# A change to a kernel

A Trainium2 kernel in raw Bass. Each change is traced through the code before it is run; then its result is given, and at the end why.

## The inputs

The reference program's inputs, by name, type and shape:

~~~text
x: float32 [6250, 128]
src: int32 [106250]
dst: int32 [106250]
edge_attr_16: float32 [106250, 16]
edge_attr_3: float32 [106250, 3]
edge_weight: float32 [106250]
edge_weight1: float32 [106250, 1]
L0_gnn_Wq: float32 [128, 128]
L0_gnn_bq: float32 [128]
L0_gnn_Wk: float32 [128, 128]
L0_gnn_bk: float32 [128]
L0_gnn_Wv: float32 [128, 128]
L0_gnn_bv: float32 [128]
L0_gnn_We1: float32 [128, 1]
L0_gnn_be1: float32 [128]
L0_gnn_We2: float32 [8, 128]
L0_gnn_be2: float32 [8]
L0_gnn_Wo: float32 [128, 128]
L0_gnn_bo: float32 [128]
L0_gnn_ln_g: float32 [128]
L0_gnn_ln_b: float32 [128]
L1_gnn_W_l: float32 [128, 128]
L1_gnn_b_l: float32 [128]
L1_gnn_W_r: float32 [128, 128]
L1_gnn_b_r: float32 [128]
L1_gnn_att: float32 [4, 32]
L1_gnn_bias: float32 [128]
L2_gnn_W: float32 [128, 128]
L2_gnn_att_src: float32 [128]
L2_gnn_att_dst: float32 [128]
L2_gnn_bias: float32 [128]
L2_gnn_gamma: float32 [128]
L2_gnn_beta: float32 [128]
L3_gnn_Wr0: float32 [128, 128]
L3_gnn_br0: float32 [128]
L3_gnn_Ws0: float32 [128, 128]
L3_gnn_Wr1: float32 [128, 128]
L3_gnn_br1: float32 [128]
L3_gnn_Ws1: float32 [128, 128]
~~~

## The kernel

This version passes the check below. Parts that the changes do not touch are left out, as marked.

~~~python
from contextlib import ExitStack, contextmanager
import concourse.bass as bass
from concourse import mybir
P = 128
N = 6250
E = 106250
D = 128
NB = 50
NP = NB * P
G = 7
R = 126
W = G * P
T = R * G
EP = T * P
SLOTS = 3
CB = 5
NC = NB // CB
assert EP >= E + N and NP >= N + P and R % SLOTS == 0 and R % 2 == 0 and NC * CB == NB and NC % 2 == 0
H0, H1 = 8, 4
HB = 50
# ... lines 21 to 30 left out
class Stage:
# ... lines 32 to 39 left out
    def ps(self, name, shape, dt=F32):
        return self.stack.enter_context(self.nc.psum_tensor(f"{self.name}_ps_{name}", shape, dt))
# ... lines 42 to 44 left out
        st = Stage(nc, name, stack)
# ... lines 46 to 55 left out
def pipelined(eng, rounds, slots, prepare, finish):
    def steps(i, more):
        for s in range(slots):
            if s + 1 < slots:
                prepare(i, s + 1)
            elif more:
                prepare(i + 1, 0)
            finish(i, s)
    prepare(0, 0)
    with eng.Fori(0, rounds - 1) as i:
        steps(i, True)
    steps(rounds - 1, False)
# ... lines 68 to 72 left out
def group(col, gi, width=1):
    return col[:, bass.ds(gi * (G * width), G * width)]
class Order:
    def __init__(self, nc, name, keep):
# ... lines 77 to 79 left out
        self.rel_rows = nc.dram_tensor(f"rel_rows_{name}", [R, 8, P], BF16).ap()
# ... lines 81 to 85 left out
        self.weight = sb("weight", [P, T])
# ... lines 87 to 90 left out
def constants(nc, keep, orders):
# ... lines 92 to 95 left out
    c.ident, c.ident_bf = sb("ident", [P, P]), sb("ident_bf", [P, P], BF16)
    c.lane, c.column = sb("lane", [P, 1]), sb("column", [P, P])
    c.before, c.after = sb("before", [P, P]), sb("after", [P, P])
    c.ones = sb("ones", [P, P])
    c.minus_pick = sb("minus_pick", [8, G, P], BF16)
    with stage(nc, "constants") as st:
        pick = st.sb("pick", [8, G, P])
        made, ones_ready, ident_ready, pick_ready, bf_ready = (
            st.sem(n) for n in ("made", "ones", "ident", "pick_ready", "bf"))
        with nc.Block() as block:
            @block.gpsimd
            def _(pool):
                pool.memset(c.ident[:], 0.0).then_inc(ident_ready, 1)
                pool.wait_ge(ident_ready, 1)
                pool.affine_select(out=c.ident[:], in_=c.ident[:], compare_op=ALU.not_equal, fill=1.0, base=0,
# ... lines 111 to 131 left out
            def _(dve):
                dve.wait_ge(ident_ready, 2)
                dve.wait_ge(made, 4)
                dve.tensor_copy(c.ident_bf[:], c.ident[:]).then_inc(bf_ready, 1)
# ... lines 136 to 141 left out
def sort_edges(nc, c, o, key_d, other_d, weight_d, real_d, counts, counted_before, count_next=None):
    with stage(nc, f"load_{o.name}") as st:
        key, other = st.sb("key", [P, T], I32), st.sb("other", [P, T], I32)
        weight, real = st.sb("weight", [P, T]), st.sb("real", [P, T])
# ... lines 146 to 155 left out
        ps_counts, ps_sums = st.ps("counts", [P, 512]), st.ps("sums", [P, 512])
# ... lines 157 to 159 left out
        with nc.Block() as block:
            @block.sync
            def _(sp):
                for buf, src in ((key, key_d), (other, other_d), (weight, weight_d), (real, real_d)):
# ... lines 164 to 166 left out
            def _(act):
                act.wait_ge(loaded, 64)
                for f, buf in enumerate((key, other, weight, real)):
                    act.copy(pay[:, :, f], buf[:]).then_inc(paid, 1)
                act.wait_ge(paid, 4)
                if not counted_before:
                    act.wait_ge(counted, 1)
                    act.copy(counts[:], ps_counts[:, 0:HB]).then_inc(copied, 1)
                    act.wait_ge(copied, 1)
            @block.vector
            def _(dve):
# ... lines 178 to 192 left out
                if not counted_before:
                    dve.sem_inc(hot_used, 2)
                    with dve.Fori(0, R // 2) as i:
# ... lines 196 to 209 left out
            def _(pe):
                pe.wait_ge(cleared, 1)
                pe.matmul(ps_counts[:, 0:HB], zero[:], zero[:, 0:HB], start=True, stop=True, skip_group_check=True)
                if not counted_before:
                    with pe.Fori(0, R // 2) as i:
                        for s in range(2):
                            gi = 2 * i + s
                            pe.wait_ge(hot_ready, 2 * gi + 2)
                            for j in range(G):
                                mm = pe.matmul(ps_counts[:, 0:HB], one_lo[:, s, :, j], one_hi[:, s, :, j],
                                               start=False, stop=True, skip_group_check=True)
                            mm.then_inc(hot_used, 1)
# ... lines 222 to 231 left out
        ps_lo, ps_key = st.ps("lo", [P, 8, P]), st.ps("key", [P, 8, P])
        ps_run, ps_look = st.ps("run", [P, 512]), st.ps("look", [P, G, 64])
# ... lines 234 to 242 left out
        with nc.Block() as block:
            @block.tensor
            def _(pe):
                def spread_keys(i, s):
                    gi = 2 * i + s
                    pe.wait_ge(keys_read, gi + 1)
                    for j in range(G):
                        col = bass.ds(gi * G + j, 1)
# ... lines 251 to 254 left out
                        mm = pe.matmul(ps_key[:, j, :], b, c.ident_bf[:], start=False, stop=True)
                    mm.then_inc(spread, 1)
# ... lines 257 to 275 left out
                pe.matmul(ps_run[:, 0:HB], c.ident[:], first[:], start=True, stop=True,
                          skip_group_check=True).then_inc(ran, 1)
                pipelined(pe, R // 2, 2, spread_keys, look_up)
            @block.scalar
            def _(act):
                with act.Fori(0, R // 2) as i:
                    for s in range(2):
                        gi = 2 * i + s
                        act.wait_ge(slot_free, gi + 1)
                        act.copy(pay_slot[:, s].rearrange("p g f -> p (g f)"),
                                 group(pay[:].rearrange("p t f -> p (t f)"), gi, 4)).then_inc(staged, 1)
                        for j in range(G):
                            k = (s * G + j) % 2
                            act.wait_ge(ran, gi * G + (j + 1))
                            act.copy(running[:, k, :], ps_run[:, 0:HB]).then_inc(snapped, 1)
            @block.vector
            def _(dve):
                def compare(i, s):
# ... lines 294 to 306 left out
                    for j in range(G):
                        dve.scalar_tensor_tensor(same[:, j, :], ps_key[:, j, :], pay[:, bass.ds(gi * G + j, 1), 0],
# ... lines 309 to 325 left out
                pipelined(dve, R // 2, 2, compare, place)
# ... lines 327 to 330 left out
            def _(pool):
                with pool.Fori(0, R // 2) as i:
                    for s in range(2):
# ... lines 334 to 337 left out
                        for j in range(G):
                            pool.indirect_dma_start(
                                o.payload, bass.IndirectOffsetOnAxis(ap=at_i[:, s, j:j + 1].bitcast(U32), axis=0),
                                pay_slot[:, s, j, :], None).then_inc(scattered[s], 16)
            @block.sync
            def _(sp):
                sp.sem_inc(slot_free, 2)
                with sp.Fori(0, R // 2) as i:
# ... lines 346 to 348 left out
    with stage(nc, f"rows_{o.name}") as st:
# ... lines 350 to 355 left out
        loaded, steps, based, based2, turned = (st.sem(n) for n in ("loaded", "steps", "based", "based2", "turned"))
        edge_keys = o.payload.rearrange("(r w) f -> r w f", w=W)
        ps_flag = st.ps("flag", [P, 2, P])
        with nc.Block() as block:
# ... lines 360 to 377 left out
            def _(dve):
# ... lines 379 to 388 left out
                link(dve.tensor_tensor(rel[:].rearrange("r (g e) -> r g e", e=P),
                                       key[:].rearrange("r (g e) -> r g e", e=P), over_tiles(firsts, P), ALU.subtract))
                link(dve.tensor_copy(rel_ones[:, 0:G, :], rel[:].rearrange("r (g e) -> r g e", e=P)))
                link(dve.tensor_tensor(o.start[:, 1:W], key[:, 1:W], key[:, 0:W - 1], ALU.not_equal))
                link(dve.tensor_tensor(o.start[:, 0:1], key[:, 0:1], last_key[0:R, :], ALU.not_equal))
                link(dve.tensor_tensor(o.end[:, 0:W - 1], key[:, 1:W], key[:, 0:W - 1], ALU.not_equal))
                link(dve.tensor_tensor(o.end[:, W - 1:W], key[:, W - 1:W], next_key[0:R, :], ALU.not_equal))
                link(dve.tensor_reduce(flag[:, 0:1], o.start[:], AX.X, ALU.max))
                link(dve.tensor_reduce(flag[:, 1:2], o.end[:], AX.X, ALU.max))
                dve.wait_ge(turned, 1)
                link(dve.tensor_copy(o.has_start[:], ps_flag[0:1, 0, 0:R]))
                link(dve.tensor_copy(o.has_end[:], ps_flag[0:1, 1, 0:R]))
            @block.tensor
            def _(pe):
                pe.wait_ge(steps, 14)
                pe.transpose(ps_flag[0:1, 0, 0:R], flag[:, 0:1], c.ident[0:R, 0:R])
                pe.transpose(ps_flag[0:1, 1, 0:R], flag[:, 1:2], c.ident[0:R, 0:R]).then_inc(turned, 1)
        rows_to_columns(nc, c, f"turn_{o.name}", [
            (rows[:, :, 1], [o.other[:, 0:T]]), (rel[:], [o.rel[:], o.rel_bf[:]]), (rows[:, :, 2], [o.weight[:]])])
        if o.real is not None:
            with stage(nc, f"real_{o.name}") as st2:
                done = st2.sem("done")
                with nc.Block() as block:
                    @block.vector
                    def _(dve):
                        dve.tensor_copy(o.real[:], rows[:, :, 3]).then_inc(done, 1)
                        dve.tensor_copy(o.length[:], rows[:, :, 2]).then_inc(done, 1)
                        dve.wait_ge(done, 2)
def rows_to_columns(nc, c, name, pairs):
    with stage(nc, name) as st:
        ps = st.ps("turn", [P, 2, 8, P])
        turned, copied = st.sem("turned"), st.sem("copied")
        with nc.Block() as block:
            @block.tensor
            def _(pe):
                done = 0
                for n, (row, cols) in enumerate(pairs):
                    if n >= 2:
                        pe.wait_ge(copied, sum(len(x) for _, x in pairs[:n - 1]))
                    for g in range(G):
                        mm = pe.transpose(ps[:, n % 2, g, 0:R], row[:, g * P:(g + 1) * P], c.ident[0:R, 0:R])
                    mm.then_inc(turned, 1)
            @block.scalar
            def _(act):
                for n, (row, cols) in enumerate(pairs):
                    act.wait_ge(turned, n + 1)
                    for col in cols:
                        act.copy(col.rearrange("p (r g) -> p g r", g=G),
                                 ps[:, n % 2, 0:G, 0:R]).then_inc(copied, 1)
                act.wait_ge(copied, sum(len(x) for _, x in pairs))
def load_weights(nc, name, loads):
    with stage(nc, name) as st:
        loaded = st.sem("loaded")
        with nc.Block() as block:
            @block.sync
            def _(sp):
                with nc.allow_non_contiguous_dma(reason="vectors across partitions, once"):
                    for dst, src in loads:
                        sp.dma_start(dst, src).then_inc(loaded, 16)
                sp.wait_ge(loaded, 16 * len(loads))
def spread_row(vec, n):
    return vec.rearrange("(o n) -> o n", o=1).to_broadcast([P, n])
def transpose_weights(nc, c, name, pairs):
    with stage(nc, name) as st:
        ps = st.ps("turn", [P, len(pairs), 512])
        turned, copied = st.sem("turned"), st.sem("copied")
        with nc.Block() as block:
            @block.tensor
            def _(pe):
                for n, (dst, src) in enumerate(pairs):
                    k, m = src.shape
                    pe.transpose(ps[0:m, n, 0:k], src, c.ident[0:k, 0:k]).then_inc(turned, 1)
            @block.vector
            def _(dve):
                for n, (dst, src) in enumerate(pairs):
                    k, m = src.shape
                    dve.wait_ge(turned, n + 1)
                    dve.tensor_copy(dst, ps[0:m, n, 0:k]).then_inc(copied, 1)
                dve.wait_ge(copied, len(pairs))
def node_tables(nc, c, name, x, weight, bias, out_w, tables, dots=None):
    with stage(nc, name) as st:
        xs, xt, y = st.sb("xs", [P, 2, CB, D]), st.sb("xt", [P, 2, CB, D]), st.sb("y", [P, 2, CB, out_w])
        prod, dot = st.sb("prod", [P, CB, D]), st.sb("dot", [P, 2, CB])
        ps_t, ps_y = st.ps("t", [P, 8, P]), st.ps("y", [P, CB, 512])
        xs_ready, turned, xt_ready, multiplied, y_ready, dot_ready, slot_free = (
            st.sem(n) for n in ("xs_ready", "turned", "xt_ready", "multiplied", "y_ready", "dot_ready", "slot_free"))
        stored = [st.sem(f"stored{s}") for s in range(2)]
        n_st = len(tables) + (dots is not None)
# ... lines 477 to 504 stand in the diff
                with dve.Fori(0, NC // 2) as i:
                    for s in range(2):
                        n = 2 * i + s
                        dve.wait_ge(multiplied, n + 3)
                        dve.wait_ge(slot_free, n + 1)
                        if bias is None:
                            dve.tensor_copy(y[:, s], ps_y[:, :, 0:out_w]).then_inc(y_ready, 1)
                        else:
                            dve.tensor_tensor(y[:, s], ps_y[:, :, 0:out_w], per_tile(bias, CB), ALU.add).then_inc(y_ready, 1)
                        if dots is not None:
                            dve.wait_ge(y_ready, n + 2)
                            dve.tensor_tensor(prod[:], y[:, s, :, 0:D], per_tile(dots[0], CB),
                                              ALU.mult).then_inc(dot_ready, 1)
                            dve.wait_ge(dot_ready, 2 * n + 1)
                            dve.tensor_reduce(dot[:, s], prod[:], AX.X, ALU.add).then_inc(dot_ready, 1)
            @block.sync
            def _(sp):
                sp.sem_inc(slot_free, 2)
                with sp.Fori(0, NC // 2) as i:
                    for s in range(2):
                        n = 2 * i + s
                        sp.wait_ge(y_ready, n + 2)
                        if dots is not None:
                            sp.wait_ge(dot_ready, 2 * n + 2)
                        for table, c0, w in tables:
                            sp.dma_start(table[bass.ds(n * (CB * P), CB * P), :].rearrange("(q p) d -> p q d", p=P),
                                         y[:, s, :, c0:c0 + w]).then_inc(stored[s], 16)
                        if dots is not None:
                            with nc.allow_non_contiguous_dma(reason="one value per node"):
                                sp.dma_start(dots[1][bass.ds(n * (CB * P), CB * P), :].rearrange("(q p) o -> p (q o)", p=P),
                                             dot[:, s]).then_inc(stored[s], 16)
                    for s in range(2):
                        sp.wait_ge(stored[s], (16 * n_st) * (i + 1))
                        sp.sem_inc(slot_free, 1)
def edge_scores(nc, c, o, name, table, table_w, window, window_w, spill, spill_at, scores, heads, mode, k):
    with stage(nc, name) as st:
        idx = st.sb("idx", [P, SLOTS, G], I32)
        rel = st.sb("rel", [P, SLOTS, G], BF16)
        rows = st.sb("rows", [P, SLOTS, G, table_w])
        win = st.sb("win", [P, SLOTS, G, window_w])
        hot_t = st.sb("hot_t", [P, SLOTS, G, P])
        prod, act_m = st.sb("prod", [P, G, D]), st.sb("act_m", [P, G, D])
        red = st.sb("red", [P, G * heads])
        ps_rel, ps_x = st.ps("rel", [P, 8, P]), st.ps("x", [P, 8, P])
        (idx_staged, rel_staged, spread, hot_ready, expanded, consumed, reduced, scored, spill_done, pool_go, multiplied,
         leaked) = (
            st.sem(n) for n in ("idx_staged", "rel_staged", "spread", "hot_ready", "expanded", "consumed", "reduced",
                                "scored", "spill_done", "pool_go", "multiplied", "leaked"))
        gathered, win_loaded, spilled = ([st.sem(f"{n}{s}") for s in range(SLOTS)]
                                         for n in ("gathered", "win_loaded", "spilled"))
        bias_mode = mode == "dot"
        if bias_mode:
            length = st.sb("length", [P, SLOTS, G])
            hidden, warm = st.sb("hidden", [P, G, P]), st.sb("warm", [P, 1])
            warmed = st.sem("warmed")
            ps_len, ps_bias = st.ps("len", [P, 8, P]), st.ps("bias", [P, G, H0])
            len_staged, len_spread, hid_ready, biased = (
                st.sem(n) for n in ("len_staged", "len_spread", "hid_ready", "biased"))
        with nc.Block() as block:
            @block.scalar
            def _(act):
                def columns_and_windows(i, s):
                    gi = SLOTS * i + s
                    act.wait_ge(consumed, gi + 1)
                    act.copy(rel[:, s], group(o.rel_bf, gi)).then_inc(rel_staged, 1)
                    if bias_mode:
                        act.copy(length[:, s], group(o.weight, gi)).then_inc(len_staged, 1)
                    _, base = nc.values_load_multi_w_load_instructions(
                        o.base[0:1, bass.ds(gi * 8, 8)], engines=[act.engine], min_val=0, max_val=N,
                        skip_runtime_bounds_check_because="keys are node numbers")
                    with nc.allow_non_contiguous_dma(reason="a row of one value per node"):
                        for j in range(G):
                            act.dma_start(win[:, s, j, :], window[bass.ds(base[j], P), :]).then_inc(win_loaded[s], 16)
                def hidden_layer(i, s):
                    gi = SLOTS * i + s
                    if bias_mode:
                        act.wait_ge(len_spread, gi + 1)
                        act.wait_ge(biased, gi + 1)
                        act.activation(hidden[:], ps_len[:, 0:G, :], ACT.Silu, bias=k["be1"],
                                       scale=k["we1"]).then_inc(hid_ready, 1)
# ... lines 585 to 588 left out
                pipelined(act, R // SLOTS, SLOTS, columns_and_windows, hidden_layer)
            @block.gpsimd
            def _(pool):
                with pool.Fori(0, R // SLOTS) as i:
                    for s in range(SLOTS):
# ... lines 594 to 598 left out
                        for j in range(G):
                            pool.indirect_dma_start(
                                rows[:, s, j, :], None, table,
                                bass.IndirectOffsetOnAxis(ap=idx[:, s, j:j + 1].bitcast(U32), axis=0)
                            ).then_inc(gathered[s], 16)
            @block.sync
            def _(sp):
                sp.sem_inc(spill_done, SLOTS)
                with sp.Fori(0, R // SLOTS) as i:
                    for s in range(SLOTS):
                        gi = SLOTS * i + s
                        sp.wait_ge(gathered[s], (16 * G) * (i + 1))
                        sp.dma_start(spill[bass.ds(gi * P, P), :].rearrange("p (g d) -> p g d", g=G),
# ... lines 612 to 618 left out
            def _(pe):
                def spread_columns(i, s):
# ... lines 621 to 623 left out
                    for j in range(G):
                        mm = pe.matmul(ps_rel[:, j, :], rel[:, s, j:j + 1].to_broadcast([P, P]), c.ident_bf[:],
                                       start=True, stop=True)
                    mm.then_inc(spread, 1)
                    if bias_mode:
                        pe.wait_ge(len_staged, gi + 1)
                        pe.wait_ge(hid_ready, gi + 1)
                        for j in range(G):
                            mm = pe.matmul(ps_len[:, j, :], length[:, s, j:j + 1].to_broadcast([P, P]), c.ident[:],
                                           start=True, stop=True)
                        mm.then_inc(len_spread, 1)
                def expand_windows(i, s):
# ... lines 636 to 639 left out
                    for j in range(G):
                        mm = pe.matmul(ps_x[:, j, 0:window_w], hot_t[:, s, j, :], win[:, s, j, :], start=True, stop=True)
                    mm.then_inc(expanded, 1)
                    if bias_mode:
                        pe.wait_ge(hid_ready, gi + 2)
                        pe.wait_ge(scored, gi + 1)
                        for j in range(G):
                            mm = pe.matmul(ps_bias[:, j, :], hidden[:, j, :], k["we2t"], start=True, stop=True)
                        mm.then_inc(biased, 1)
                if bias_mode:
                    pe.sem_inc(biased, 1)
                pipelined(pe, R // SLOTS, SLOTS, spread_columns, expand_windows)
            @block.vector
            def _(dve):
# ... lines 654 to 658 left out
                def score(i, s):
# ... lines 660 to 664 left out
                    out = scores[:, bass.ds(gi * (G * heads), G * heads)]
# ... lines 666 to 675 left out
                    elif mode == "gat2":
# ... lines 677 to 680 left out
                        dve.tensor_tensor(prod[:], act_m[:], per_tile(k["att"]), ALU.mult).then_inc(multiplied, 1)
                        dve.wait_ge(multiplied, gi + 1)
                        dve.tensor_reduce(out, prod[:].rearrange("p g (h d) -> p (g h) d", h=heads),
                                          AX.X, ALU.add).then_inc(scored, 1)
                    else:
                        dve.tensor_tensor(prod[:], rows[:, s], per_tile(k["att"]), ALU.mult).then_inc(multiplied, 1)
                        dve.wait_ge(multiplied, gi + 1)
# ... lines 688 to 698 left out
                pipelined(dve, R // SLOTS, SLOTS, one_hot, score)
                dve.wait_ge(scored, R + 1)
def weighted_sum(nc, c, o, name, acc, alpha, heads, spill=None, table=None):
    with stage(nc, name) as st:
# ... lines 703 to 705 left out
        ps_sum = st.ps("sum", [P, SLOTS, 8, P])
# ... lines 707 to 712 left out
        if spill is not None:
            ps_diff = st.ps("diff", [P, 8, P])
# ... lines 715 to 718 left out
        def messages(eng, i, s):
            w = alpha[:, bass.ds((SLOTS * i + s) * (G * heads), G * heads)]
# ... lines 721 to 723 left out
        with nc.Block() as block:
            if spill is not None:
                @block.sync
                def _(sp):
                    with sp.Fori(0, R // SLOTS) as i:
                        for s in range(SLOTS):
                            sp.wait_ge(differed[s], i + 1)
                            sp.dma_start(rel_rows[:, s, :], o.rel_rows[bass.ds(SLOTS * i + s, 1)]
                                         .rearrange("r g e -> (r g) e")).then_inc(rel_loaded[s], 16)
                            sp.wait_ge(ready[s], i + 1)
                            sp.dma_start(rows[:, s].rearrange("p g d -> p (g d)"),
                                         spill[bass.ds((SLOTS * i + s) * P, P), :]).then_inc(loaded[s], 16)
                @block.gpsimd
                def _(pool):
                    for s in range(SLOTS):
                        pool.sem_inc(ready[s], 1)
                    with pool.Fori(0, R // SLOTS) as i:
# ... lines 741 to 748 left out
                def _(act):
                    with act.Fori(0, R // SLOTS) as i:
# ... lines 751 to 758 left out
            else:
                @block.scalar
                def _(act):
                    with act.Fori(0, R // SLOTS) as i:
                        for s in range(SLOTS):
                            act.wait_ge(ready[s], i + 1)
                            act.copy(idx[:, s], group(o.other, SLOTS * i + s)).then_inc(idx_staged[s], 1)
                @block.gpsimd
                def _(pool):
                    with pool.Fori(0, R // SLOTS) as i:
                        for s in range(SLOTS):
                            pool.wait_ge(idx_staged[s], i + 1)
                            pool.sem_inc(pool_go, 1)
                            for j in range(G):
                                pool.indirect_dma_start(
                                    rows[:, s, j, :], None, table,
                                    bass.IndirectOffsetOnAxis(ap=idx[:, s, j:j + 1].bitcast(U32), axis=0)
                                ).then_inc(loaded[s], 16)
            @block.vector
            def _(dve):
# ... lines 779 to 783 left out
                def first_keys(gi, groups):
                    _, base = nc.values_load_multi_w_load_instructions(
                        o.base[0:1, bass.ds(gi * 8, groups * 8)], engines=[dve.engine], min_val=0, max_val=N,
                        skip_runtime_bounds_check_because="keys are node numbers")
                    return base
                def add(i, s, base=None):
                    base = base or first_keys(SLOTS * i + s, 1)
                    dve.wait_ge(summed[s], i + 2)
                    for j in range(G):
                        at = parts[j % 2][:, bass.ds(base[j], P)]
# ... lines 794 to 802 left out
                if spill is None:
                    for s in range(SLOTS):
                        dve.sem_inc(ready[s], 1)
                    pipelined(dve, R // SLOTS, SLOTS, gathered_messages, add)
                else:
                    with dve.Fori(0, R // SLOTS) as i:
# ... lines 809 to 816 left out
            def _(pe):
                def differences(i, s):
# ... lines 819 to 821 left out
                    for g0, g1 in ((0, 4), (4, G)):
                        mm = pe.matmul(ps_diff[:, g0:g1, :], rel_rows[:, s, :], c.minus_pick[:, g0:g1, :],
                                       start=True, stop=True)
                    mm.then_inc(differed[s], 1)
                def sums(i, s):
# ... lines 827 to 830 left out
                    for j in range(G):
                        mm = pe.matmul(ps_sum[:, s, j, :], msg[:, s, j, :], hot[:, s, j, :], start=True, stop=True)
                    mm.then_inc(summed[s], 1)
                for s in range(SLOTS):
                    pe.sem_inc(summed[s], 1)
                if spill is None:
                    with pe.Fori(0, R // SLOTS) as i:
                        for s in range(SLOTS):
                            sums(i, s)
                else:
# ... lines 841 to 843 left out
                    pipelined(pe, R // SLOTS, SLOTS, differences, sums)
def segment_softmax(nc, c, o, name, scores, heads, first, spare):
    with stage(nc, name) as st:
# ... lines 847 to 857 left out
        ps_row, ps_col, ps_turn = st.ps("row", [P, 512]), st.ps("col", [P, 512]), st.ps("turn", [P, 2, 8, P])
        ps_flags = [ps_row[0:heads, n * P:n * P + R] for n in (2, 3)]
        (steps, turned, copied, flags_spread, last_ready, row_turned, row_ready, col_turned, exp_in, exp_out, max_in, max_t,
         diag_ready, max_all, inverse_ready, scaled, back, out) = (
            st.sem(n) for n in ("steps", "turned", "copied", "flags_spread", "last_ready", "row_turned", "row_ready",
# ... lines 863 to 866 left out
        with nc.Block() as block:
            @block.tensor
            def _(pe):
                for to, flag in zip(ps_flags, (o.has_start, o.has_end)):
                    pe.matmul(to, c.ones[0:1, 0:heads], flag[:], start=True, stop=True).then_inc(flags_spread, 1)
                for h in range(heads):
                    if h >= 2:
                        pe.wait_ge(copied, h - 1)
                    for t in range(G):
                        mm = pe.transpose(ps_turn[0:R, h % 2, t, :], cols[:, t, h, :], c.ident[:])
                    mm.then_inc(turned, 1)
                if first:
                    pe.wait_ge(max_in, 1)
                    pe.transpose(ps_row[0:heads, 0:R], col_max[:], c.ident[0:R, 0:R]).then_inc(max_t, 1)
# ... lines 881 to 883 left out
                for n in range(n_carry):
                    pe.wait_ge(last_ready, n + 1)
                    pe.transpose(ps_row[0:heads, 0:R], last[:], c.ident[0:R, 0:R]).then_inc(row_turned, 1)
                    pe.wait_ge(row_ready, n + 1)
                    row = chain_row[:, 0:R] if n % 2 == 0 else chain_row[:, 1:R + 1]
                    pe.transpose(ps_col[0:R, 0:heads], row, c.ident[0:heads, 0:heads]).then_inc(col_turned, 1)
                pe.wait_ge(copied, heads)
                for h in range(heads):
# ... lines 892 to 894 left out
                    for t in range(G):
                        mm = pe.transpose(ps_turn[:, h % 2, t, 0:R], e[:, h, t * P:(t + 1) * P], c.ident[0:R, 0:R])
                    mm.then_inc(back, 1)
            @block.scalar
            def _(act):
                for h in range(heads):
                    act.wait_ge(turned, h + 1)
                    act.copy(e[:, h].rearrange("r (g j) -> r g j", g=G), ps_turn[0:R, h % 2, 0:G, :]).then_inc(copied, 1)
# ... lines 903 to 908 left out
                for h in range(heads):
                    act.wait_ge(back, h + 1)
                    act.copy(cols[:, :, h, :], ps_turn[:, h % 2, 0:G, 0:R]).then_inc(out, 1)
# ... lines 912 to 919 left out
            def _(dve):
# ... lines 921 to 955 left out
                if first:
# ... lines 957 to 966 left out
                    link(dve.tensor_scalar(max_diag[:], c.ident[0:heads, 0:heads], head_max[:, 0:1], None, ALU.mult))
# ... lines 968 to 1008 left out
            def _(dve):
                link = Chain(dve, steps)
                link(dve.memset(half_pi[:], two_pi / 4))
                link(dve.tensor_scalar(u[:], o.length[:], 0.5 / CUTOFF, None, ALU.mult))
                link(dve.tensor_copy(ui[:], u[:]))
                link(dve.tensor_copy(v[:], ui[:]))
                link(dve.tensor_tensor(u[:], u[:], v[:], ALU.subtract))
                link(dve.scalar_tensor_tensor(u[:], u[:], -1.0, u[:], ALU.mult, ALU.max))
                link(dve.tensor_scalar(v[:], u[:], -1.0, 1.0, ALU.mult, ALU.add))
                link(dve.tensor_tensor(u[:], u[:], v[:], ALU.min))
                dve.sem_inc(turn_ready, 1)
                link(dve.tensor_scalar(inside[:], o.length[:], CUTOFF, 0.5, ALU.is_lt, ALU.mult))
                dve.wait_ge(sined, 1)
                link(dve.scalar_tensor_tensor(cut[:], v[:], 1.0, inside[:], ALU.add, ALU.mult))
            @block.scalar
            def _(act):
                act.wait_ge(turn_ready, 1)
                act.activation(v[:], u[:], ACT.Sin, bias=half_pi[:, 0:1], scale=-two_pi).then_inc(sined, 1)
                act.wait_ge(sined, 1)
def batch_norm_relu(nc, acc, k):
    with stage(nc, "batch_norm") as st:
        sq = st.sb("sq", [P, N])
        m, scale, ss = st.sb("m", [P, 1]), st.sb("scale", [P, 1]), st.sb("ss", [P, 1])
        steps, centred, squared, scaled, out = (st.sem(n) for n in ("steps", "centred", "squared", "scaled", "out"))
        var_ready, rooted = st.sem("var_ready"), st.sem("rooted")
        a = acc[:, 0:N]
        with nc.Block() as block:
            @block.vector
            def _(dve):
                link = Chain(dve, steps)
                link(dve.tensor_scalar(a, a, k["bias"], None, ALU.add))
                link(dve.tensor_reduce(m[:], a, AX.X, ALU.add))
                link(dve.tensor_scalar(m[:], m[:], 1.0 / N, None, ALU.mult))
                link(dve.tensor_scalar(a, a, m[:, 0:1], None, ALU.subtract))
                dve.sem_inc(centred, 1)
                dve.wait_ge(squared, 1)
                link(dve.tensor_scalar(scale[:], ss[:], 1.0 / N, LN_EPS, ALU.mult, ALU.add))
                link(dve.reciprocal(m[:], scale[:]))
                dve.sem_inc(var_ready, 1)
                dve.wait_ge(rooted, 1)
                link(dve.tensor_tensor(scale[:], scale[:], k["gamma"], ALU.mult))
                dve.sem_inc(scaled, 1)
            @block.scalar
            def _(act):
                act.wait_ge(centred, 1)
                act.activation(sq[:], a, ACT.Square, accum_out=ss[:, 0:1]).then_inc(squared, 1)
                act.wait_ge(squared, 1)
                act.wait_ge(var_ready, 1)
                act.activation(scale[:], m[:], ACT.Sqrt).then_inc(rooted, 1)
                act.wait_ge(scaled, 1)
                act.activation(a, a, ACT.Relu, bias=k["beta"], scale=scale[:, 0:1]).then_inc(out, 1)
                act.wait_ge(out, 1)
def node_update(nc, c, name, acc, x, mode, k):
    with stage(nc, name) as st:
        at, h, y = (st.sb(n, [P, 2, CB, D]) for n in ("at", "h", "y"))
        stats, mv = st.sb("stats", [P, 2, CB, 6]), st.sb("mv", [P, 2, CB, 2])
        ve, inverse, rs = (st.sb(n, [P, 2, CB]) for n in ("ve", "inverse", "rs"))
        var_ready, rs_ready, stats_go = st.sem("var_ready"), st.sem("rs_ready"), st.sem("stats_go")
        ps_y = st.ps("y", [P, 2, 8, P])
        at_ready, multiplied, steps, product_used = (
            st.sem(n) for n in ("at_ready", "multiplied", "steps", "product_used"))
        own = mode in ("conv", "last")
        if own:
            xs, xt, z = (st.sb(n, [P, 2, CB, D]) for n in ("xs", "xt", "z"))
            ps_t = st.ps("t", [P, 2, 8, P])
            xs_ready, turned, xt_ready, z_ready, z_free = (
                st.sem(n) for n in ("xs_ready", "turned", "xt_ready", "z_ready", "z_free"))
            stored = [st.sem(f"stored{s}") for s in range(2)]
        store = {"conv": k.get("table"), "last": k.get("out")}.get(mode)
        n_norms = {"attend": 2, "plain": 1, "conv": 0, "last": 1}[mode]
        n_steps = (2 * {"attend": 5, "plain": 1 + (k.get("b") is not None), "conv": 3, "last": 3}[mode]
                   + n_norms * (4 * CB + 5))
        with nc.Block() as block:
            @block.scalar
            def _(act):
                def operands(i, _):
                    for s in range(2):
                        n = 2 * i + s
                        act.wait_ge(multiplied, n + 1)
                        act.copy(at[:, s].rearrange("p q d -> p (q d)"),
# ... lines 1089 to 1095 stand in the diff
                        act.wait_ge(var_ready, i * n_norms + (l + 1))
                        act.activation(rs[:], inverse[:], ACT.Sqrt).then_inc(rs_ready, 1)
                pipelined(act, NC // 2, 1, operands, roots)
            @block.tensor
# ... lines 1100 to 1113 stand in the diff
                            out_q = ps_y[:, s, q, :]
                            if mode == "plain":
                                mm = pe.transpose(out_q, at[:, s, q, :], c.ident[:])
                            elif mode == "attend":
                                mm = pe.matmul(out_q, at[:, s, q, :], k["w"], start=True, stop=True)
                            else:
                                pe.matmul(out_q, at[:, s, q, :], k["wr"], start=True, stop=False)
                                mm = pe.matmul(out_q, xt[:, s, q, :], k["ws"], start=False, stop=True)
                        mm.then_inc(multiplied, 1)
            @block.vector
            def _(dve):
                dve.sem_inc(product_used, 1)
                with dve.Fori(0, NC // 2) as i:
                    count, norms = [0], [0]
                    def link(*several):
                        for ins in several:
                            count[0] += 1
                            ins.then_inc(steps, 1)
                        dve.wait_ge(steps, i * n_steps + count[0])
                    def both(step):
                        link(*[step(s) for s in range(2)])
                    def layer_norm(dst, src):
                        blocks = [(s, q) for s in range(2) for q in range(CB)]
                        link(*[dve.bn_stats(stats[:, s, q, :], src(s)[:, q, :]) for s, q in blocks])
                        dve.sem_inc(stats_go, 1)
                        link(*[dve.bn_aggr(mv[:, s, q, :], stats[:, s, q, :]) for s, q in blocks])
                        link(dve.tensor_scalar(ve[:], mv[:, :, :, 1], LN_EPS, None, ALU.add))
                        norms[0] += 1
                        dve.reciprocal(inverse[:], ve[:]).then_inc(var_ready, 1)
                        both(lambda s: dve.tensor_tensor(dst(s), src(s), over_tiles(mv[:, s, :, 0], D), ALU.subtract))
                        dve.wait_ge(rs_ready, i * n_norms + norms[0])
                        both(lambda s: dve.tensor_tensor(dst(s), dst(s), over_tiles(rs[:, s], D), ALU.mult))
                    xb = lambda s: x[:, bass.ds((2 * i + s) * CB, CB), :]
                    h_of, y_of = (lambda s: h[:, s]), (lambda s: y[:, s])
                    product = lambda s: ps_y[:, s, 0:CB, :]
                    dve.wait_ge(multiplied, 2 * i + 4)
                    if k.get("b") is not None:
                        both(lambda s: dve.tensor_tensor(h[:, s], ps_y[:, s, 0:CB, :], per_tile(k["b"], CB), ALU.add))
                        dve.sem_inc(product_used, 1)
                        product = h_of
                    if mode == "attend":
                        both(lambda s: dve.tensor_tensor(y[:, s], product(s), xb(s), ALU.add))
                        layer_norm(h_of, y_of)
                        both(lambda s: dve.tensor_tensor(y[:, s], h[:, s], per_tile(k["g"], CB), ALU.mult))
                        both(lambda s: dve.tensor_tensor(h[:, s], y[:, s], per_tile(k["be"], CB), ALU.add))
                        both(lambda s: dve.tensor_tensor(y[:, s], h[:, s], xb(s), ALU.add))
                        layer_norm(xb, y_of)
                    elif mode == "plain":
                        both(lambda s: dve.tensor_tensor(y[:, s], product(s), xb(s), ALU.add))
                        if k.get("b") is None:
                            dve.sem_inc(product_used, 1)
                        layer_norm(xb, y_of)
                    elif mode == "conv":
                        dve.wait_ge(z_free, 2 * i + 2)
                        both(lambda s: dve.tensor_scalar(k["nodes"][:, bass.ds((2 * i + s) * CB, CB), :], product(s), 0.0,
                                                         None, ALU.max))
                        both(lambda s: dve.tensor_scalar(z[:, s], product(s), 0.0, None, ALU.max))
                        dve.sem_inc(z_ready, 2)
                    else:
                        both(lambda s: dve.tensor_scalar(y[:, s], product(s), 0.0, None, ALU.max))
                        both(lambda s: dve.tensor_tensor(h[:, s], y[:, s], xb(s), ALU.add))
                        dve.wait_ge(z_free, 2 * i + 2)
                        layer_norm(lambda s: z[:, s], h_of)
                        dve.sem_inc(z_ready, 2)
                    assert count[0] == n_steps, (mode, count[0], n_steps)
            if store is not None:
                @block.sync
                def _(sp):
                    sp.sem_inc(z_free, 2)
                    with sp.Fori(0, NC // 2) as i:
                        for s in range(2):
                            n = 2 * i + s
                            sp.wait_ge(z_ready, n + 1)
                            sp.dma_start(store[bass.ds(n * (CB * P), CB * P), :].rearrange("(q p) d -> p q d", p=P),
                                         z[:, s]).then_inc(stored[s], 16)
                        for s in range(2):
                            sp.wait_ge(stored[s], 16 * (i + 1))
                            sp.sem_inc(z_free, 1)
def gnn_kernel(nc, out, x_in, src, dst, length, edge_weight, real, p):
    with ExitStack() as keep:
# ... lines 1194 to 1270 left out
        weighted_sum(nc, c, by_dst, "sum3", acc, by_dst.weight, 1, table=x_table)
        node_update(nc, c, "conv0", acc, x, "conv",
                    {"own": x, "wr": conv_w[:, 0], "ws": conv_w[:, 1], "b": conv_b[:, 0], "nodes": h_nodes,
# ... lines 1274 to 1276 left out
        node_update(nc, c, "conv1", acc, x, "last",
                    {"own": h_nodes, "wr": conv_w[:, 2], "ws": conv_w[:, 3], "b": conv_b[:, 1], "out": out})
# ... lines 1279 to 1299 left out
def kernel(**inputs):
# ... lines 1301 to 1308 left out
    nothing = np.zeros(EP - E, np.float32)
    x = np.asarray(inputs["x"])
    arrays = {
# ... lines 1312 to 1315 left out
        "weight": columns(inputs["edge_weight"], nothing),
# ... lines 1317 to 1325 left out
    gnn_kernel(nc, out, aps["x"], aps["src"], aps["dst"], aps["length"], aps["weight"], aps["real"],
# ... lines 1327 to 1329 left out
~~~

## The check

Each version is built for the chip and then run in the instruction-level simulator with its race detector on. The run must end, and the outputs must be finite and agree with the reference within bounds. A version can fail by a data race, a semaphore race, a deadlock, NaN or inf, wrong values, a read of memory that it has not written, or a refusal by the build. The simulator fills memory that was never written with NaN and refuses most reads of bytes that still belong to an earlier tile.

## Change 1, to the kernel above

~~~diff
--- before.py
+++ after.py
@@ -477,28 +477,32 @@
         with nc.Block() as block:
             @block.scalar
             def _(act):
-                with act.Fori(0, NC // 2) as i:
-                    for s in range(2):
-                        n = 2 * i + s
-                        act.wait_ge(multiplied, n + 1)
-                        act.copy(xs[:, s], x[:, bass.ds(n * CB, CB), :]).then_inc(xs_ready, 1)
-                        act.wait_ge(turned, n + 1)
-                        act.copy(xt[:, s], ps_t[:, 0:CB, :]).then_inc(xt_ready, 1)
+                def rows_in(i, s):
+                    act.copy(xs[:, s], x[:, bass.ds((2 * i + s) * CB, CB), :]).then_inc(xs_ready, 1)
+                def turned_in(i, s):
+                    n = 2 * i + s
+                    act.wait_ge(turned, n + 1)
+                    act.wait_ge(multiplied, n + 1)
+                    act.copy(xt[:, s], ps_t[:, 0:CB, :]).then_inc(xt_ready, 1)
+                pipelined(act, NC // 2, 2, rows_in, turned_in)
             @block.tensor
             def _(pe):
+                def turns(i, s):
+                    pe.wait_ge(xs_ready, 2 * i + s + 1)
+                    pe.wait_ge(xt_ready, 2 * i + s + 1)
+                    for q in range(CB):
+                        mm = pe.transpose(ps_t[:, q, :], xs[:, s, q, :], c.ident[:])
+                    mm.then_inc(turned, 1)
+                def products(i, s):
+                    n = 2 * i + s
+                    pe.wait_ge(xt_ready, n + 2)
+                    pe.wait_ge(y_ready, n + 1)
+                    for q in range(CB):
+                        mm = pe.matmul(ps_y[:, q, 0:out_w], xt[:, s, q, :], weight, start=True, stop=True)
+                    mm.then_inc(multiplied, 1)
                 pe.sem_inc(multiplied, 2)
-                with pe.Fori(0, NC // 2) as i:
-                    for s in range(2):
-                        n = 2 * i + s
-                        pe.wait_ge(xs_ready, n + 1)
-                        for q in range(CB):
-                            mm = pe.transpose(ps_t[:, q, :], xs[:, s, q, :], c.ident[:])
-                        mm.then_inc(turned, 1)
-                        pe.wait_ge(xt_ready, n + 1)
-                        pe.wait_ge(y_ready, n + 1)
-                        for q in range(CB):
-                            mm = pe.matmul(ps_y[:, q, 0:out_w], xt[:, s, q, :], weight, start=True, stop=True)
-                        mm.then_inc(multiplied, 1)
+                pe.sem_inc(xt_ready, 1)
+                pipelined(pe, NC // 2, 2, turns, products)
             @block.vector
             def _(dve):
                 dve.sem_inc(y_ready, 1)
@@ -1089,7 +1093,9 @@
                                  acc[:, bass.ds(n * (CB * P), CB * P)]).then_inc(at_ready, 1)
                         if own:
                             act.copy(xs[:, s], k["own"][:, bass.ds(n * CB, CB), :]).then_inc(xs_ready, 1)
-                            act.wait_ge(turned, n + 1)
+                    if own:
+                        for s in range(2):
+                            act.wait_ge(turned, 2 * i + s + 1)
                             act.copy(xt[:, s], ps_t[:, s, 0:CB, :]).then_inc(xt_ready, 1)
                 def roots(i, _):
                     for l in range(n_norms):
@@ -1100,14 +1106,16 @@
             def _(pe):
                 pe.sem_inc(multiplied, 2)
                 with pe.Fori(0, NC // 2) as i:
+                    if own:
+                        for s in range(2):
+                            pe.wait_ge(xs_ready, 2 * i + s + 1)
+                            for q in range(CB):
+                                mm = pe.transpose(ps_t[:, s, q, :], xs[:, s, q, :], c.ident[:])
+                            mm.then_inc(turned, 1)
                     for s in range(2):
                         n = 2 * i + s
                         pe.wait_ge(at_ready, n + 1)
                         if own:
-                            pe.wait_ge(xs_ready, n + 1)
-                            for q in range(CB):
-                                mm = pe.transpose(ps_t[:, s, q, :], xs[:, s, q, :], c.ident[:])
-                            mm.then_inc(turned, 1)
                             pe.wait_ge(xt_ready, n + 1)
                         pe.wait_ge(product_used, i + 1)
                         for q in range(CB):
~~~

### Trace

1. The hunks.
- Hunk 1, `node_tables`, ACT: the loop becomes `pipelined(act, 5, 2, rows_in, turned_in)`. `rows_in` writes `xs[:, s]` and has no wait. The `multiplied` wait moves in front of the copy `ps_t` to `xt[:, s]`.
- Hunk 1, PE: split into `turns` (reads `xs`, writes `ps_t`, increments `turned`) and `products` (reads `xt`, writes `ps_y`, increments `multiplied`). New wait `xt_ready >= n + 1` in `turns`, `xt_ready` seeded with 1, `products` waits `n + 2`.
- Hunk 2, `node_update`, ACT: the two `ps_t[:, s]` to `xt[:, s]` copies move behind both `at`/`xs` copies.
- Hunk 3, `node_update`, PE: both slots' transposes move ahead of the products.
- No buffer, shape or PSUM allocation changes.

2. Order in `node_tables`. NC = 10, n = 2i + s runs 0 to 9, slot n % 2. `pipelined` yields prepare(0), then prepare(n + 1), finish(n) for each n, with no prepare(10).
- ACT: R0, R1, X0, R2, X1, R3, X2, ..., R9, X8, X9 (R = `rows_in`, X = `turned_in`).
- PE: T0, T1, M0, T2, M1, ..., T9, M8, M9.
The last R reads `x` blocks 45 to 49, inside NB = 50.

3. Can the run stall? `xt_ready` is 1 plus the number of finished X; `multiplied` is 2 plus the number of finished M.
- T0: `xs_ready >= 1` (R0), `xt_ready >= 1` (seed).
- X0: `turned >= 1` (T0), `multiplied >= 1` (seed).
- T1: `xs_ready >= 2` (R1), `xt_ready >= 2` (X0).
- M0: `xt_ready >= 2`, `y_ready >= 1` (DVE seed).
- X1: `turned >= 2`, `multiplied >= 2` (seed).
- T2: R2 and `xt_ready >= 3` (X1). M1: X1 and `y_ready >= 2`, which DVE gives after `multiplied >= 3` (M0).
- X5: T5 and `multiplied >= 6` (M3), both earlier on PE than T6, which waits for X5.
- M9: `xt_ready >= 11`, reached with ten X. DVE's last wait on `multiplied` is for 12, reached with ten M.
No cycle appears.

4. `ps_t`, one buffer, columns 0 to 5·128 fp32, 2560 bytes, two banks. Does T(n) overwrite it before X(n−1) has read it? `pe.wait_ge(xt_ready, 2 * i + s + 1)` needs n finished X, that is X0 to X(n−1). Closed by that line. X(n) reads after `turned >= n + 1`, and T(n+1) waits for X(n), so PE and ACT never share these banks.

5. `xt[:, s]`. X(n) overwrites what M(n−2) read. `act.wait_ge(multiplied, n + 1)` needs n − 1 finished M, M0 to M(n−2): for n = 2 it is M0, for n = 9 it is M7. The increment sits on the last matmul, and the Trainium skill ("TensorE: Matmul & The Clock Gate") states that matmuls start and end in program order. M(n) reads after `xt_ready >= n + 2`, which is X(n). Both directions hold.

6. `xs[:, s]`. R(n+2) overwrites the slot that T(n) reads, and its own wait is gone. Is the write ordered behind that read? In ACT's stream R2 follows X0, and X0 is preceded by `act.wait_ge(turned, 1)`, met only by T0's completion. R3 follows the wait `turned >= 2` (T1, slot 1). R9 follows the wait of X7, `turned >= 8`, which is T7, the last reader of slot 1. The Trainium skill ("PSUM — Partial Sum Buffer") states that the ScalarE queue is strict FIFO, so R(n+2) cannot start ahead of the wait that holds X(n). The write after write R(n), R(n+2) runs through R(n), `xs_ready`, T(n), `turned`, R(n+2). R0 and R1 are first writes to separate slots, and T0, T1 read them after `xs_ready` 1 and 2.

7. Semaphore ambiguity. `xt_ready` now has two incrementing engines: the PE seed and ACT. Can a wait be met by the wrong mix? The only waiter is PE, and the seed stands before its first wait. ACT's first increment needs `turned >= 1`, which comes from T0, issued after the seed. So the seed precedes every ACT increment. `multiplied`: ACT's waits for 1 and 2 now come after `turned >= 1`, hence after the seed of 2; M0's increment needs X0, and the wait for 2 at X1 is already met by the seed. `xs_ready`: R0 and R1 now run with no wait between them; both are on ACT's FIFO queue, and a wait for 1 means R0. How the detector counts two in-flight increments from one engine is not stated in the Trainium skill.

8. `ps_y` in `node_tables`. M(n) still waits `y_ready >= n + 1`, DVE's copy of n − 1, and DVE reads after `multiplied >= n + 3`. T(n+1) now runs beside DVE's read of `ps_y`, but writes `ps_t`: 4096 bytes, banks apart from the five banks of `ps_y`. No shared bank.

9. `node_update`, order with `own`. ACT per round i: wait `multiplied >= 2i + 1`, at0, xs0, wait `multiplied >= 2i + 2`, at1, xs1, wait `turned >= 2i + 1`, xt0, wait `turned >= 2i + 2`, xt1. PE: T0, T1, M0, M1. With slots = 1, ACT runs operands(i + 1) before roots(i).
- Round 0: seeds cover both `multiplied` waits; T0, T1 get `xs_ready` 1, 2; M0, M1 get `xt_ready` 1, 2.
- operands(1) needs `multiplied >= 3, 4` (M0, M1 of round 0) and `turned >= 3, 4`. PE reaches T of round 1 directly after M1 of round 0, waiting only on `xs_ready`. The `product_used` wait comes later, and DVE increments it before any `rs_ready` wait. roots(0) is therefore reached.
- Round 4: `turned >= 10`, ten increments. No stall.

10. `node_update` hazards.
- `ps_t[:, s]` in round i + 1 against xt copy of round i: PE passed `pe.wait_ge(xt_ready, n + 1)` for both s in round i before it issues the next transposes.
- Banks: each slot is 8·128·4 = 4096 bytes, two banks, so T1 writing slot 1 beside ACT reading slot 0 is no collision.
- `xs[:, s]` in round i + 1 against T of round i: ACT passed `turned >= 2i + 2` at the end of round i.
- `xt[:, s]` in round i + 1 against M(s) of round i: `multiplied >= 2i + 4` was passed before at1, covering both products.
- Modes without `own` skip both new blocks; their streams are unchanged.

11. Weighing. No operand is new, no space grows, and every count reaches its final wait. No fault was found on the printed lines. The riskiest new access is the wait-free `act.copy(xs[:, s], ...)` in `rows_in`, closed by `act.wait_ge(turned, n + 1)` in the preceding `turned_in`; next is the reuse of `ps_t`, closed by the new `xt_ready` wait in `turns`. The remaining risk is a semaphore report on the seeded `xt_ready`. The version is expected to pass.

Verdict before the run: it passes the check (chance of passing: 88 in 100).

### Result

The version passed the check.

## Why change 1 passed

A near version failed with a data race:

~~~text
PsumBankConflict: PSUM bank conflict (core 0): Activation READ(qkv_ps_t) and the earlier PE WRITE(qkv_ps_t) both use PSUM bank 1, partitions 0-31, and nothing orders them: the earlier instruction is PE instruction #6216 and engine Activation is only synchronized with PE instructions through #6213.
Prior Instruction I-1433 :  PE Matmult out=[dt.float32@qkv_ps_t_set+896:[[1536, 128], [1, 128]]] in=[dt.float32@const_ident_set:[[128, 128], [1, 128]], dt.float32@qkv_xs_set+896:[[1280, 128], [1, 128]]] start_tensor_calc=True stop_tensor_calc=True is_transpose=True tile_size=(128, 128) tile_position=(0, 0) 
[cut]
~~~

From that version to this one:

~~~diff
--- before.py
+++ after.py
@@ -470,6 +470,5 @@
         xs, xt, y = st.sb("xs", [P, 2, CB, D]), st.sb("xt", [P, 2, CB, D]), st.sb("y", [P, 2, CB, out_w])
         prod, dot = st.sb("prod", [P, CB, D]), st.sb("dot", [P, 2, CB])
-        ps_t, ps_y = st.ps("t", [P, 12, P]), st.ps("y", [P, CB, 512])
-        turned_at = lambda s: ps_t[:, s * CB:(s + 1) * CB, :]
+        ps_t, ps_y = st.ps("t", [P, 8, P]), st.ps("y", [P, CB, 512])
         xs_ready, turned, xt_ready, multiplied, y_ready, dot_ready, slot_free = (
             st.sem(n) for n in ("xs_ready", "turned", "xt_ready", "multiplied", "y_ready", "dot_ready", "slot_free"))
@@ -485,5 +484,5 @@
                     act.wait_ge(turned, n + 1)
                     act.wait_ge(multiplied, n + 1)
-                    act.copy(xt[:, s], turned_at(s)).then_inc(xt_ready, 1)
+                    act.copy(xt[:, s], ps_t[:, 0:CB, :]).then_inc(xt_ready, 1)
                 pipelined(act, NC // 2, 2, rows_in, turned_in)
             @block.tensor
@@ -491,10 +490,11 @@
                 def turns(i, s):
                     pe.wait_ge(xs_ready, 2 * i + s + 1)
+                    pe.wait_ge(xt_ready, 2 * i + s + 1)
                     for q in range(CB):
-                        mm = pe.transpose(turned_at(s)[:, q, :], xs[:, s, q, :], c.ident[:])
+                        mm = pe.transpose(ps_t[:, q, :], xs[:, s, q, :], c.ident[:])
                     mm.then_inc(turned, 1)
                 def products(i, s):
                     n = 2 * i + s
-                    pe.wait_ge(xt_ready, n + 1)
+                    pe.wait_ge(xt_ready, n + 2)
                     pe.wait_ge(y_ready, n + 1)
                     for q in range(CB):
@@ -502,4 +502,5 @@
                     mm.then_inc(multiplied, 1)
                 pe.sem_inc(multiplied, 2)
+                pe.sem_inc(xt_ready, 1)
                 pipelined(pe, NC // 2, 2, turns, products)
             @block.vector
~~~

The weakest place is `ps_t` in `node_tables`. `pipelined` issues the transposes of chunk n + 1 ahead of the products of chunk n, so the products' `xt_ready` wait no longer precedes them. The new `pe.wait_ge(xt_ready, 2 * i + s + 1)` in `turns`, with the seed `pe.sem_inc(xt_ready, 1)`, holds them until ACT's copy of chunk n has finished.

The near version lacked that wait and split `st.ps("t", [P, 12, P])` into two slots of five 512-byte blocks. Slot 0 covers bytes 0 to 2559 and slot 1 bytes 2560 to 5119, so both use bank 1 (2048 to 4095). The message's write at +896 is block 7, fed from `xs` +896 = 640 + 256, slot 1 with q = 2. The slot 1 copy is ordered against every slot 1 transpose by `turned` and by the products' `xt_ready` wait, so the read is the slot 0 copy, whose `turned` wait does not cover the next chunk's transposes, which write slot 1; #6216 lies three instructions past #6213.

The rule is in the message and in the Trainium skill, "PSUM — Partial Sum Buffer": two engines must be ordered per bank and quadrant, even on disjoint columns.

In `node_update` the same overlap is safe because each slot of `[P, 2, 8, P]` is 4096 bytes, two whole banks. The chip was not run.

The trace in hindsight. Step 4 decided it: it tied the reuse of `ps_t` to the new `xt_ready` wait in `turns`, the line whose absence gave the near version's conflict. Step 10 closed the matching bank question in `node_update` with 4096 bytes per slot. Step 11 ranked the wait-free `xs` copy above `ps_t`; the near run failed on `ps_t`. Steps 8 and 10 rested on PSUM tensors starting on bank boundaries, which the printed lines do not show. The pass settles, for the simulator only, step 7's doubt about two in-flight `xs_ready` increments and step 11's doubt about the seeded `xt_ready`.

To carry over. When pipelining moves PE writes to PSUM ahead of another engine's read of the previous chunk, convert each slot to a byte range and then to 2 KiB banks. Slots that share a bank and quadrant need the write and the read ordered, for example by a wait on the reader's completion, even when their columns are disjoint.
